# A change to a kernel

A Trainium2 kernel in raw Bass. Each change is traced through the code before it is run; then its result is given, and at the end why.

## The inputs

From the reference program:

~~~python
kernel_name = 'mk_cond_resid_d4_seqx_r4_c012d0'
~~~

The reference program's inputs, by name, type and shape:

~~~text
x: float32 [64, 64, 512]
itok_B_0_15: int32 [64]
itok_B_0_6: int32 [64]
itok_Bx257_0_4111: int32 [64, 257]
itok_B_37_3939: int32 [64]
itok_B_0_7: int32 [64]
fside_8xS_0: float32 [8, 64]
L0_cond_W: float32 [16, 512, 512]
L0_cond_b: float32 [16, 512]
L1_cond_W: float32 [512, 512]
L1_cond_A: float32 [8, 16, 512]
L1_cond_Bm: float32 [8, 512, 16]
L1_cond_scalings: float32 [8]
L2_cond_Wq: float32 [512, 512]
L2_cond_Wk: float32 [256, 512]
L2_cond_Wv: float32 [256, 512]
L2_cond_Wo: float32 [512, 512]
L2_cond_q_norm_scale: float32 [64]
L2_cond_k_norm_scale: float32 [64]
L2_cond_k_blocks: float32 [4112, 4, 16, 64]
L2_cond_v_blocks: float32 [4112, 4, 16, 64]
L3_cond_weights: float32 [8, 64, 64]
~~~

## The kernel

This version passes the check below. Parts that the changes do not touch are left out, as marked.

~~~python
import concourse.bass as bass
from concourse import mybir
from contextlib import ExitStack
F32 = mybir.dt.float32
F32R = mybir.dt.float32r
I32 = mybir.dt.int32
ALU = mybir.AluOpType
ACT = mybir.ActivationFunctionType
AX = mybir.AxisListType
NB, T, D = 64, 64, 512
P = 128
DC = D // P
NP = NB // 2
NE, NA, RANK, NS = 16, 8, 16, 8
H, G, HD = 8, 4, 64
GP = G // 2
# ... lines 17 to 19 left out
KVD = 2 * G * HD
# ... lines 21 to 42 left out
KV_EARLY = 4
PACE = 3
PV_INCS = 1
WARM, WARM_X, WARM_T, WARM_Q, WARM_KEYS = 9, 6, 6, 24, 26
OWN = P
BANK = 512
S0 = (0, 3 * BANK - NK, NK, 3 * BANK - 2 * NK)
PLACE = (0, 1, 3, 2)
XT0 = 4 * DC * D
ROT0 = XT0 + 2 * DC * P
TAB0 = ROT0 + 3 * 12 * HD
CS0 = TAB0 + 2 * 2 * 4 * 32
def build(nc, a):
    ctx = ExitStack()
    with ctx:
        def sb(name, shape, dt=F32, scope=ctx):
            return scope.enter_context(nc.sbuf_tensor(name, shape, dt))
        def sem(name):
            return ctx.enter_context(nc.semaphore(name))
# ... lines 62 to 68 stand in the diff
        ident = sb("ident", [P, P])
        iota = sb("iota", [P, WIN])
        gains = sb("gains", [P, 2, 4, 32])
        reals = sb("reals", [P, REALS])
        fcols, mrow, run_row, scaling = (reals[:, c0:c1] for c0, c1 in zip(REAL_COLS, REAL_COLS[1:]))
        gain_in = reals[:, REAL_COLS[4]:].rearrange("p (w d) -> p w d", w=2)
        numbers = sb("numbers", [P, 1 + NB], I32)
        own_len, kvl_row = numbers[:, 0:1], numbers[:, 1:]
        ids_sb = sb("ids_sb", [1, 4, NB], I32)
        neg_half = sb("neg_half", [P, 12])
        first_key = sb("first_key", [P, NB])
        odd_i = sb("odd_i", [P, NB], I32)
        odd = sb("odd", [P, NB])
        beyond = sb("beyond", [P, NB])
        idx = sb("idx", [P, NB, 4], I32)
        scol = sb("scol", [P, 24])
        icol = sb("icol", [P, 16], I32)
        win_i = sb("win_i", [P, 2, WSLOT], I32)
        win_f = sb("win_f", [P, 2, WSLOT])
# ... lines 88 to 104 left out
        ring = sb("ring", [P, KV_SLOTS * 3 * KVD])
# ... lines 106 to 111 left out
        x_in = sb("x_in", [P, 2, D])
        bias_in = sb("bias_in", [P, 2, D])
        xb = x_in
        x1 = sb("x1", [P, 2, D])
        x2 = sb("x2", [P, 2, D])
        sq = sb("sq", [P, 12, HD])
        ss = sb("ss", [P, 2, 12])
        rms = sb("rms", [P, 2, 12])
        q_rot = sb("q_rot", [P, 2, D])
        kv_out = sb("kv_out", [P, 2, KVD])
        q_t = sb("q_t", [P, 2, 2, DC, T])
        stage = sb("stage", [P, DC * (2 * D + KVD)])
        w1_stage = stage[:, 0:DC * D].rearrange("p (c n) -> p c n", c=DC)
        wqkv_stage = stage[:, DC * D:].rearrange("p (c n) -> p c n", c=DC)
        wo_stage = w1_stage
        tok_row = stage[:, 0:NRUN * BLK].rearrange("p (r o) -> p r o", o=BLK)
        with ExitStack() as first:
            w1_hi, w1_lo = (sb(n, [P, DC, D], F32R, first) for n in ("w1_hi", "w1_lo"))
            wqkv_hi, wqkv_lo = (sb(n, [P, DC, D + KVD], F32R, first) for n in ("wqkv_hi", "wqkv_lo"))
# ... lines 131 to 137 stand in the diff
            x1t_hi, x1t_lo, x2t_hi, x2t_lo = (sb(n, [P, DC, P], F32R, first) for n in ("x1t_hi", "x1t_lo", "x2t_hi", "x2t_lo"))
        q_in = sb("q_in", [P, 4, GP, P])
        wo_hi, wo_lo = (sb(n, [P, DC, D], F32R) for n in ("wo_hi", "wo_lo"))
        kt = sb("kt", [P, 2, GP, T + NK])
        big = sb("big", [P, 2 * 2 * G * NK])
        sm = big[:, 0:2 * G * NK].rearrange("p (s g n) -> p s g n", s=2, g=G)
        prob = big[:, 2 * G * NK:].rearrange("p (s n) -> p s n", s=2)
        mask = sb("mask", [P, 2, T + NK])
        neg_max = sb("neg_max", [P, 2, G])
        row_sum = sb("row_sum", [P, 2, G])
        recip = sb("recip", [P, 2, G])
        pt = sb("pt", [P, 2, 2, 2, P])
        pt2 = sb("pt2", [P, 2, P])
        ot_hi, ot_lo = (sb(n, [P, 2, DC, P], F32R) for n in ("ot_hi", "ot_lo"))
        x2_in, x3, x4 = x_in, bias_in, x1
        bd = sb("bd", [P, 2, P])
        sbias = sb("sbias", [P, 2, 1])
        banks = ctx.enter_context(nc.psum_tensor("banks", [P, 8 * BANK], F32))
        ps = [banks[:, BANK * i:BANK * (i + 1)] for i in range(8)]
        ps_l0, ps_t2, ps_t3, ps_t1, ps_q, ps_kv, ps_la, ps_l1 = ps
        ps_s = [banks[:, n:n + NK] for n in S0]
        ps_kt, ps_pt, ps_pt2, ps_x = ps[3], ps[4:6], ps[6][:, 0:GP * P], ps[7]
        ps_o = [ps[4 + p][:, 0:P] for p in range(GP)]
        o_view = banks[:, 4 * BANK:6 * BANK].rearrange("p (g n) -> p g n", g=GP)[:, :, 0:P].rearrange("p g (c t) -> p g c t", t=T)
# ... lines 162 to 169 left out
        rows_ready, idx_t, idx_ready = sem("rows_ready"), sem("idx_t"), sem("idx_ready")
        ld_in = [sem(f"ld_in{i}") for i in range(2)]
        ld_xt = [sem(f"ld_xt{i}") for i in range(2)]
        ld_w0 = [sem(f"ld_w0{i}") for i in range(4)]
        ld_first, ld_rope = sem("ld_first"), sem("ld_rope")
        l0_done, t1_done, la_done, h_done = sem("l0_done"), sem("t1_done"), sem("la_done"), sem("h_done")
        t2_done, qkv_done, t3_done = sem("t2_done"), sem("qkv_done"), sem("t3_done")
        x1_ready, x2_ready = sem("x1_ready"), sem("x2_ready")
        ld_pb = [sem(f"ld_pb{i}") for i in range(2)]
        pa_ready, pb_hi_ready, pb_ready, pb_set = sem("pa_ready"), sem("pb_hi_ready"), sem("pb_ready"), sem("pb_set")
        xa_hi_ready, xa_ready = sem("xa_hi_ready"), sem("xa_ready")
        ss_ready, ab_ready = sem("ss_ready"), sem("ab_ready")
        wo_hi_ready, wo_lo_ready, othi_ready = sem("wo_hi_ready"), sem("wo_lo_ready"), sem("othi_ready")
        w_hi_ready, w1_lo_ready, wqkv_lo_ready = sem("w_hi_ready"), sem("w1_lo_ready"), sem("wqkv_lo_ready")
        x1hi_ready, x1lo_ready, x2hi_ready, x2lo_ready = (sem(n) for n in ("x1hi_ready", "x1lo_ready", "x2hi_ready", "x2lo_ready"))
        x1t_ready, qt_ready, sqv_ready = sem("x1t_ready"), sem("qt_ready"), sem("sqv_ready")
        xb_ready, tab_ready, rms_a, rms_ready = sem("xb_ready"), sem("tab_ready"), sem("rms_a"), sem("rms_ready")
        rot_sum, rot_ready = sem("rot_sum"), sem("rot_ready")
        kv_done, sqk_ready, v_ready, k_last, q_last = (sem(n) for n in ("kv_done", "sqk_ready", "v_ready", "k_last", "q_last"))
# ... lines 189 to 195 stand in the diff
        s_shared, s_done, kt_done, pt_done, pv_done = sem("s_shared"), sem("s_done"), sem("kt_done"), sem("pt_done"), sem("pv_done")
        wo_done, l3_done = sem("wo_done"), sem("l3_done")
        ld_mask = sem("ld_mask")
        mask_ready, sm_ready, recip_ready = sem("mask_ready"), sem("sm_ready"), sem("recip_ready")
        pt0_ready, pt1_ready, pt2_ready, ot_ready = sem("pt0_ready"), sem("pt1_ready"), sem("pt2_ready"), sem("ot_ready")
        x3_ready, x4_ready = sem("x3_ready"), sem("x4_ready")
        e_ready, kt_ready, prob_ready = sem("e_ready"), sem("kt_ready"), sem("prob_ready")
        st_out = [sem(f"st_out{i}") for i in range(2)]
        SMALL_DMAS = 2
        IN_DMAS = 5
        TOK_PARTS = 4
        PAIR_DMAS = 5
        def loop(eng, step, slots, first, end, last):
            for n in range(first):
                step(n, n // slots, n % slots)
            with eng.Fori(first // slots, last // slots) as j:
                for s in range(slots):
                    step(j * slots + s, j, s)
            for n in range(last, end):
# ... lines 215 to 218 left out
        def on(n, lag, count):
            return not isinstance(n, int) or 0 <= n - lag < count
        def wait(eng, semaphore, value):
            if not isinstance(value, int) or value > 0:
                eng.wait_ge(semaphore, value)
# ... lines 224 to 230 left out
        def _(sp):
# ... lines 232 to 234 left out
            def load_in(k, j, s):
# ... lines 236 to 238 left out
                sp.dma_start(xt[:, s, :, :], a["xt"][bass.ds(k, 1)].rearrange("o p c t -> (o p) c t")).then_inc(ld_xt[s], 16)
                for h in range(2):
                    e = sp.value_load(ids_sb[0:1, 0, bass.ds(k * 2 + h, 1)], min_val=0, max_val=NE - 1)
                    sp.dma_start(w0[:, 2 * s + h, :], a["w0"][bass.ds(e, 1)].rearrange("o p n -> (o p) n")).then_inc(
                        ld_w0[2 * s + h], 16)
                    if h == 0:
                        sp.dma_start(x_in[:, s, :], a["x"][bass.ds(k, 1)].rearrange("o p d -> (o p) d")).then_inc(ld_in[s], 16)
                    sp.dma_start(bias_in[T * h:T * h + T, s, :], a["b0"][bass.ds(e, 1)].rearrange(
                        "o d -> (o d)").partition_broadcast(T)).then_inc(ld_in[s], 16)
                    p0 = sp.value_load(ids_sb[0:1, 2, bass.ds(k * 2 + h, 1)], min_val=0, max_val=NSLOT * BLK - T)
                    sp.dma_start(cs[T * h:T * h + T, s, :], a["rope"][bass.ds(p0, T), :]).then_inc(ld_in[s], 16)
            def load_first():
                half = DC * D // 2
                expert = []
                for h in range(2):
                    expert.append(sp.value_load(ids_sb[0:1, 0, h:h + 1], min_val=0, max_val=NE - 1))
                    sp.dma_start(w0[:, h, 0:half], a["w0"][bass.ds(expert[h], 1), :, 0:half].rearrange("o p n -> (o p) n")).then_inc(
                        ld_first, 16)
                for h in range(2):
                    sp.dma_start(w0[:, h, half:], a["w0"][bass.ds(expert[h], 1), :, half:].rearrange("o p n -> (o p) n")).then_inc(
                        ld_w0[h], 16)
                sp.dma_start(x_in[:, 0, :], a["x"][0]).then_inc(ld_in[0], 16)
                for h in range(2):
                    sp.dma_start(bias_in[T * h:T * h + T, 0, :], a["b0"][bass.ds(expert[h], 1)].rearrange(
# ... lines 263 to 269 left out
                for h in range(2):
                    p0 = sp.value_load(ids_sb[0:1, 2, h:h + 1], min_val=0, max_val=NSLOT * BLK - T)
                    sp.dma_start(cs[T * h:T * h + T, 0, :], a["rope"][bass.ds(p0, T), :]).then_inc(ld_rope, 16)
            load_first()
            load_in(1, 0, 1)
            def phase_one(k, j, s):
                if on(k, 0, NP):
                    load_in(k, j, s)
                if on(k, 3, NP):
                    t = (s + 1) % 2
                    sp.wait_ge(x2_ready, k - 2)
                    sp.dma_start(x2_dram[bass.ds(k - 3, 1)].rearrange("o p d -> (o p) d"), x2[:, t, :]).then_inc(st_x2[t], 16)
                if on(k, 4, NP):
# ... lines 283 to 288 left out
                    sp.dma_start(new_rows[bass.ds((k - 4) * P, P), :], kv_out[:, s, :]).then_inc(st_kv[s], 16)
# ... lines 290 to 299 left out
            sp.dma_start(blk_row[:, :], blk_dram.rearrange("b n -> (b n)").partition_broadcast(P)).then_inc(runs_loaded, 16)
            sp.wait_ge(w1_lo_ready, 1)
            sp.wait_ge(wqkv_lo_ready, 2)
            n = NB // TOK_PARTS
            for i in range(TOK_PARTS):
                sp.dma_start(tok_row[:, n * RUNS * i:n * RUNS * (i + 1), :].rearrange("p r o -> p (r o)"),
                             tok_dram[n * i:n * (i + 1), :].rearrange("b n -> (b n)").partition_broadcast(P)).then_inc(runs_loaded, 16)
                phase_one(6 + i, 3 + i // 2, i % 2)
            with sp.Fori(5, NP // 2) as j:
                for s in range(2):
                    phase_one(j * 2 + s, j, s)
            sp.wait_ge(merged_ready, 1)
            sp.dma_start(wo_stage, a["wo"]).then_inc(ld_wo, 16)
            for k in range(NP, NP + 4):
                phase_one(k, k // 2, k % 2)
            for s in range(2):
                sp.wait_ge(st_q[s], (NP // 2 - s) * 16)
                sp.wait_ge(st_x2[s], NP // 2 * 16)
            sp.wait_ge(pool_set, 3)
# ... lines 319 to 335 stand in the diff
                        sp.wait_ge(x4_ready, k + 1 + i)
                        sp.dma_start(a["out"][bass.ds(k, 1), :, n0:n1].rearrange("o p d -> (o p) d"), x4[:, t, n0:n1]).then_inc(st_out[t], 16)
                if s % 2 == 0 and on(b, 2, NB):
                    k, t = (b // 2 if isinstance(b, int) else j * 2 + s // 2) - 1, 1 - s // 2
                    wait(sp, x4_ready, k - 1)
                    sp.dma_start(x2_in[:, t, :], x2_dram[bass.ds(k, 1)].rearrange("o p d -> (o p) d")).then_inc(ld_pair[t], 16)
                    for h in range(2):
                        u = sp.value_load(ids_sb[0:1, 1, bass.ds(k * 2 + h, 1)], min_val=0, max_val=NS - 1)
                        sp.dma_start(bd[T * h:T * h + T, t, T * h:T * h + T],
                                     a["w3"][bass.ds(u, 1)].rearrange("o c d -> (o c) d")).then_inc(ld_pair[t], 16)
                        sp.dma_start(sbias[T * h:T * h + T, t, :],
                                     a["b3"][bass.ds(u, 1)].rearrange("o d n -> (o d) n")).then_inc(ld_pair[t], 16)
            loop(sp, phase_two, 4, 8, NB + 6, NB - 4)
            for t in range(2):
                sp.wait_ge(st_out[t], (NP // 2 + (len(COLUMN_PARTS) - 1 if t == (NP - 1) % 2 else 0)) * 16)
                sp.wait_ge(st_kv[t], NP // 2 * 16)
            sp.wait_ge(writer_stored, 48)
            sp.wait_ge(none_stored, 16)
        @block.gpsimd
        def _(pool):
            nc.gpsimd.memset(none_i[:, :], NONE).then_inc(pool_set, 1)
            nc.gpsimd.memset(neg_half[:, :], -0.5).then_inc(pool_set, 1)
            nc.gpsimd.memset(pair_b[:, :, :], 0.0).then_inc(pb_set, 1)
            nc.gpsimd.memset(pair_a[:, :, :, :, ROLE_ROWS:], 0.0).then_inc(pb_set, 1)
            pool.wait_ge(win_idx_ready, 1)
            for w in range(2):
                pool.indirect_dma_start(out=win_i[:, w, :], out_offset=None, in_=a["windows"],
                                        in_offset=bass.IndirectOffsetOnAxis(ap=icol[:, 4 + w:5 + w], axis=0)).then_inc(win_loaded, 16)
            def store_writers():
                pool.wait_ge(none_stored, 16)
                pool.wait_ge(merged_ready, 1)
                for m in range(3):
                    n = P if m < 2 else NB
                    pool.indirect_dma_start(out=writer, out_offset=bass.IndirectOffsetOnAxis(ap=wr_idx[0:n, m:m + 1], axis=0),
                                            in_=merged_i[0:n, m, :], in_offset=None,
                                            bounds_check=NBLK - 1, oob_is_err=False).then_inc(writer_stored, 16)
            def load_writers(w0, w1):
                pool.wait_ge(writer_stored, 48)
                pool.wait_ge(cols_i, 1)
                for w in range(w0, min(w1, WHALF)):
                    pool.indirect_dma_start(out=table_i[:, w, :], out_offset=None, in_=writer,
                                            in_offset=bass.IndirectOffsetOnAxis(ap=win_both[:, w:w + 1], axis=0)).then_inc(
                                                table_loaded, 16)
            def sum_x_bias(k, j, s):
                pool.wait_ge(ld_in[s], IN_DMAS * 16 * (j + 1) - (2 * 16 if isinstance(s, int) and s == 0 else 0))
                nc.gpsimd.tensor_tensor(xb[:, s, :], x_in[:, s, :], bias_in[:, s, :], ALU.add).then_inc(xb_ready, 1)
            SIDE = {PREP_STEP + 3 * MERGE_PARTS: store_writers}
            for n in range(3):
                SIDE[PREP_STEP + 3 * MERGE_PARTS + 1 + n] = lambda n=n: load_writers(4 * n, 4 * n + 4)
            def phase_one(k, j, s):
                if on(k, 2, NP):
                    pool.wait_ge(ss_ready, k - 1)
                    nc.gpsimd.tensor_tensor(rms[:, s, :], ss[:, s, :], neg_half[:, :], ALU.pow).then_inc(rms_ready, 1)
                    pool.wait_ge(ab_ready, k - 1)
                    wait(pool, rot_ready, k - 2)
                    nc.gpsimd.tensor_tensor(rot[:, :, :], rot_a[:, :, :], rot_b[:, :, :], ALU.add).then_inc(rot_sum, 1)
                    pool.wait_ge(rot_sum, k - 1)
                    pool.wait_ge(rms_ready, k - 1)
                    wait(pool, t3_done, k - 3)
                    wait(pool, st_kv[s], 16 * (j - 1))
                    nc.gpsimd.tensor_tensor(q_rot[:, s, :].rearrange("p (g d) -> p g d", d=HD), rot[:, 0:8, :],
# ... lines 397 to 406 stand in the diff
                        pool.wait_ge(ld_rope, 2 * 16)
# ... lines 408 to 413 stand in the diff
            pool.wait_ge(gains_ready, 1)
            def gather_old(b):
                s = b % KV_SLOTS
                if b >= KV_SLOTS:
                    pool.wait_ge(pv_done, PV_INCS * (b - KV_SLOTS + 1))
                if s == ROT0 // (3 * KVD) and b < KV_SLOTS:
                    pool.wait_ge(q_last, 1)
                n = b - KV_AHEAD - PACE + 1
                if n >= 0:
                    pool.wait_ge(s_done, G * n + 2)
                pool.indirect_dma_start(out=kv[:, s, 0:PAIR, :].rearrange("p c n -> p (c n)"), out_offset=None, in_=old_pairs,
                                        in_offset=bass.IndirectOffsetOnAxis(ap=idx[:, b, 0:1], axis=0)).then_inc(g_old[s], 16)
            def gather_first():
                pool.wait_ge(idx_ready, 1)
                pool.wait_ge(l0_done, NP)
                for b in range(KV_EARLY):
                    gather_old(b)
            SIDE[NP - 1] = gather_first
            loop(pool, phase_one, 2, 4, NP + 1, PREP_STEP)
# ... lines 433 to 437 left out
            pool.wait_ge(h_done, NP)
# ... lines 439 to 443 left out
            def gather_new(b):
                s = b % KV_SLOTS
                n = b - PACE
                if n == 0:
                    pool.wait_ge(s_done, G)
                if n > 0:
                    pool.wait_ge(pt_done, 3 * n)
                pool.indirect_dma_start(out=kv[0:OWN, s, 2, :], out_offset=None, in_=new_rows,
                                        in_offset=bass.IndirectOffsetOnAxis(ap=idx[0:OWN, b, 3:4], axis=0)).then_inc(g_new[s], 16)
                pool.wait_ge(g_old[s], 16 * (b // KV_SLOTS + 1))
                for c in range(2):
                    if n >= 0 and c == 0:
                        pool.wait_ge(kt_done, 2 * n + 4)
                    if n == -1 and c == 1:
                        pool.wait_ge(s_done, 1)
                    if n >= 0 and c == 1:
                        pool.wait_ge(prob_ready, G * n + 2)
                    pool.indirect_dma_start(out=kv[:, s, c, :], out_offset=None, in_=new_rows,
                                            in_offset=bass.IndirectOffsetOnAxis(ap=idx[:, b, 1 + c:2 + c], axis=0),
# ... lines 463 to 471 left out
        def _(pe):
# ... lines 473 to 475 left out
            def warm_up(count):
                for _ in range(count):
                    nc.tensor.matmul(ps_l1[:, 0:P], none_i[:, 0:P].bitcast(F32), none_i[:, P:2 * P].bitcast(F32), start=True, stop=True)
# ... lines 479 to 562 left out
            def phase_one(k, j, s):
# ... lines 564 to 589 left out
                if not (isinstance(k, int) and k == 1):
                    project_inputs(k, s)
                if on(k, 2, NP):
                    transpose_queries(k, s)
                if isinstance(k, int) and k == NP:
                    pe.wait_ge(x1_ready, NP)
                    keep_warm(WARM_Q)
                if on(k, 0, NP):
                    if isinstance(k, int) and k < 2:
                        adapt_down(k, s)
                    wait(pe, x2_ready, k)
                    if isinstance(k, int) and k == 0:
                        pe.wait_ge(w_hi_ready, 1)
                        pe.wait_ge(w1_lo_ready, 1)
                    pe.wait_ge(x1hi_ready, k + 1)
                    pe.wait_ge(x1lo_ready, k + 1)
                    for x_part, w_part in ((x1t_hi, w1_hi), (x1t_hi, w1_lo), (x1t_lo, w1_hi)):
                        for c in range(DC):
                            nc.tensor.matmul(ps_l1[:, :], x_part[:, c, :], w_part[:, c, :],
# ... lines 609 to 615 stand in the diff
            pe.wait_ge(ab_ready, NP)
            pe.wait_ge(sqv_ready, NP)
            pe.wait_ge(qt_ready, NP)
            own_kt = ps_kt[:, 0:T + NK].rearrange("p (n t) -> p n t", t=T)[:, 0::5, :]
            def transpose_keys(b, j, s, p):
                if p == 0:
                    pe.wait_ge(g_old[s], 16 * (j + 1))
                    pe.wait_ge(g_new[s], 48 * (j + 1))
                wait(pe, kt_ready, 2 * b + p)
                for c in range(2):
                    nc.tensor.transpose(ps_kt[:, T + c * P:T + (c + 1) * P], kv[:, s, c, p * P:(p + 1) * P], ident[:, :])
                last = nc.tensor.transpose(own_kt, kv[:, s, 2, p * P:(p + 1) * P], ident[:, :])
                last.then_inc(kt_done, 1)
            keep_warm(WARM_KEYS)
            for p in range(GP):
                transpose_keys(0, 0, 0, p)
            def phase_two(b, j, s):
                r = (s - 1) % KV_SLOTS
                first_half, second_half = s % 2 == 1 and on(b, 3, NB), s % 2 == 0 and on(b, 4, NB)
# ... lines 635 to 641 stand in the diff
                        r0, k0 = HD * (g % 2), T * (1 - PLACE[g] % 2)
                        return nc.tensor.matmul(banks[:, S0[g] + n0:S0[g] + n1], q_in[r0:r0 + HD, s % 4, g // 2, :],
                                                kt[r0:r0 + HD, s % 2, g // 2, k0 + n0:k0 + n1], start=True, stop=True)
                    piece(2, BANK - NK, NK).then_inc(s_shared, 1)
                    piece(1, 0, NK).then_inc(s_done, 1)
                    piece(0, 0, NK).then_inc(s_done, 1)
                    piece(3, P, NK)
                    piece(2, 0, BANK - NK).then_inc(s_done, 1)
                    pe.wait_ge(s_shared, b + 1)
                    piece(3, 0, P).then_inc(s_done, 1)
                def transpose_probs():
                    pe.wait_ge(prob_ready, G * b)
                    wait(pe, pt2_ready, b - 1)
                    for p in range(GP):
                        last = nc.tensor.transpose(ps_pt2[:, p * P:(p + 1) * P], prob[:, r % 2, (5 * p + 2) * P:(5 * p + 3) * P], ident[:, :])
                    last.then_inc(pt_done, 1)
                    wait(pe, ot_ready, b - 1)
                    for p, copied in ((0, pt0_ready), (1, pt1_ready)):
                        wait(pe, copied, b - 1)
# ... lines 661 to 665 left out
                def values():
# ... lines 667 to 669 left out
                    for p in range(GP):
                        for c in range(2):
                            for q in range(2):
                                v0 = G * HD + (2 * p + q) * HD
                                nc.tensor.matmul(ps_o[p][HD * q:HD * q + HD, :], kv[:, r, c, v0:v0 + HD], pt[:, p, PLACE[2 * p + q] % 2, c, :],
                                                 start=(c == 0), stop=False, skip_group_check=True)
                    for q in range(2):
                        for p in range(GP):
                            v0, e = G * HD + (2 * p + q) * HD, PLACE[2 * p + q] % 2
# ... lines 679 to 723 left out
        def _(act):
# ... lines 725 to 728 left out
            def take_adapters(k, s):
                for h in range(2):
                    n = act.value_load(ids_sb[0:1, 3, bass.ds(k * 2 + h, 1)], min_val=0, max_val=NA - 1)
                    act.dma_start(pair_b[T * h:T * h + ROLE_ROWS, s, :], a["lb"][bass.ds(n, 1)].rearrange("o q d -> (o q) d")).then_inc(
                        ld_pb[s], 16)
                    last = nc.scalar.activation(
                        pair_a[:, s, h, :, 0:ROLE_ROWS].rearrange("p c (q r) -> p c q r", r=RANK),
                        lora_a[:, :, bass.ds(n * RANK, RANK)].unsqueeze(2).to_broadcast([P, DC, ROLES, RANK]), ACT.Copy,
                        scale=scaling[:, bass.ds(n, 1)])
                last.then_inc(pa_ready, 1)
            def round_adapters(k, j, s):
                act.wait_ge(ld_pb[s], 2 * 16 * (j + 1))
                wait(act, pb_ready, k)
                nc.scalar.activation(pair_b_hi[:, :], pair_b[:, s, :], ACT.Copy, scale=fcols[:, BPART:BPART + 1]).then_inc(pb_hi_ready, 1)
            act.wait_ge(ld_ids, 16)
            act.wait_ge(ld_small, 2 * 16)
            act.wait_ge(pb_set, 2)
            act.wait_ge(ld_la, 16)
            for k in range(2):
                take_adapters(k, k)
            round_adapters(0, 0, 0)
            def copy_queries(k, j, s):
                act.wait_ge(t3_done, k - 1)
                wait(act, st_q[s], 16 * j - 16)
                nc.scalar.activation(q_t[:, s, :, :, :], ps_t3[:, :].rearrange("p (c h t) -> p h c t", c=DC, h=2),
# ... lines 754 to 761 stand in the diff
                    act.wait_ge(t2_done, k)
                    wait(act, qkv_done, k - 1)
                    nc.scalar.activation(x2t_hi[:, :, :].rearrange("p c t -> p (c t)"), ps_t2[:, :], ACT.Copy).then_inc(x2hi_ready, 1)
                if on(k, 0, NP):
                    act.wait_ge(t1_done, k + 1)
                    wait(act, h_done, k)
                    nc.scalar.activation(x1t_hi[:, :, :].rearrange("p c t -> p (c t)"), ps_t1[:, :], ACT.Copy).then_inc(x1hi_ready, 1)
                    nc.scalar.activation(x1t[:, :, :].rearrange("p c t -> p (c t)"), ps_t1[:, :], ACT.Copy).then_inc(x1t_ready, 1)
                if on(k, 0, NP):
# ... lines 771 to 776 stand in the diff
                if isinstance(k, int) and k == 0:
                    act.wait_ge(ld_wkv, 2 * 16)
                    nc.scalar.activation(wqkv_hi[:, :, D:], wqkv_stage[:, :, D:], ACT.Copy).then_inc(w_hi_ready, 1)
                if isinstance(k, int) and k == NP:
                    act.wait_ge(kv_done, 1)
                    act.wait_ge(ss_ready, k - 1)
                    nc.scalar.activation(sq[:, 8:12, :].rearrange("p g d -> p (g d)"), ps_kv[:, 0:256], ACT.Square).then_inc(sqk_ready, 1)
                    act.wait_ge(st_kv[r], 16 * (j - 1 + s))
                    nc.scalar.activation(kv_out[:, r, 256:512], ps_kv[:, 256:512], ACT.Copy).then_inc(v_ready, 1)
                    act.wait_ge(qkv_done, k)
                    nc.scalar.activation(sq[:, 0:8, :].rearrange("p g d -> p (g d)"), ps_q[:, :], ACT.Square).then_inc(sqv_ready, 1)
                    copy_queries(k, j, s)
                    store_queries(k, s)
                elif on(k, 1, NP):
                    act.wait_ge(qkv_done, k)
                    wait(act, ss_ready, k - 1)
                    nc.scalar.activation(sq[:, 0:8, :].rearrange("p g d -> p (g d)"), ps_q[:, :], ACT.Square)
                    nc.scalar.activation(sq[:, 8:12, :].rearrange("p g d -> p (g d)"), ps_kv[:, 0:256], ACT.Square)
                    wait(act, st_kv[r], 16 * (j - 1 + s))
                    nc.scalar.activation(kv_out[:, r, 256:512], ps_kv[:, 256:512], ACT.Copy).then_inc(sqv_ready, 1)
# ... lines 797 to 804 stand in the diff
            act.wait_ge(ld_wo, 16)
            act.wait_ge(h_done, NP)
            act.wait_ge(qkv_done, NP)
            nc.scalar.activation(wo_hi[:, :, :], wo_stage, ACT.Copy).then_inc(wo_hi_ready, 1)
            phase_one(NP + 1, (NP + 1) // 2, (NP + 1) % 2)
            def copy_keys(b, s, p):
                act.wait_ge(kt_done, 2 * b + p + 1)
                wait(act, s_done, G * b - G if not isinstance(b, int) or b >= 2 else 0)
                nc.scalar.activation(kt[:, s % 2, p, :], ps_kt[:, 0:T + NK], ACT.Copy).then_inc(kt_ready, 1)
            for p in range(GP):
                copy_keys(0, 0, p)
            def phase_two(b, j, s):
                def exps(g):
                    act.wait_ge(sm_ready, G * b + g + 1)
                    wait(act, pt_done, 3 * b - 3)
                    nc.scalar.activation(prob[:, s % 2, PLACE[g] * NK:(PLACE[g] + 1) * NK], sm[:, s % 2, g, :], ACT.Exp, bias=neg_max[:, s % 2, g:g + 1],
                                         scale=-1.0, accum_out=row_sum[:, s % 2, g:g + 1]).then_inc(e_ready, 1)
                def copy_second():
                    act.wait_ge(pt_done, 3 * b)
                    wait(act, pv_done, b - 1)
                    nc.scalar.activation(pt[:, 1, :, :, :].rearrange("p q c t -> p (q c t)"), ps_pt[1][:, :], ACT.Copy).then_inc(pt1_ready, 1)
                def copy_own():
                    act.wait_ge(pt_done, 3 * b - 2)
                    nc.scalar.activation(pt2[:, :, :].rearrange("p q t -> p (q t)"), ps_pt2[:, 0:GP * P], ACT.Copy).then_inc(pt2_ready, 1)
# ... lines 829 to 831 left out
                early = 1 if s % 2 == 1 or ramp else G
# ... lines 833 to 840 left out
                if on(b, 0, NB):
                    for g in range(early, G):
# ... lines 843 to 845 left out
                if on(b, 1, NB):
# ... lines 847 to 850 left out
                    nc.scalar.activation(ot_hi[:, ((s - 1) % 4) // 2, :, T * h:T * h + T].rearrange("p (g c) t -> p g c t", g=GP),
# ... lines 852 to 854 left out
        def _(dve):
# ... lines 856 to 864 left out
            link(V.tensor_scalar(icol[:, 2:3], own_len, float(WIN), 0.0, ALU.subtract, ALU.max))
# ... lines 866 to 879 left out
            link(V.tensor_scalar(tmp1[:, :], mrow[:, :], scol[:, 3:4], None, ALU.subtract))
# ... lines 881 to 883 left out
            for h in range(2):
                link(V.tensor_scalar(xa_parts[T * h:T * h + T, T - T * h:P - T * h], mrow[T * h:T * h + T, 0:T], 0.0, None, ALU.mult))
# ... lines 886 to 889 left out
            link(V.tensor_tensor(first_key[:, :], first_key[:, :], odd[:, :], ALU.subtract))
# ... lines 891 to 937 left out
            def shift_rows(part):
                for i in range(3 * part, min(3 * part + 3, BITS - 1)):
# ... lines 940 to 942 left out
                    link(V.tensor_tensor(shifted[:, 0:size], src[:, 2 ** n:2 ** n + size], src[:, 0:size], ALU.subtract))
                    link(V.scalar_tensor_tensor(dst[:, 0:size], shifted[:, 0:size], bits[:, n:n + 1], src[:, 0:size], ALU.mult, ALU.add))
                if part == 2:
                    link(V.tensor_tensor(shifted[:, 0:T], rows[0][:, WIN - 1:NK - 1], rows[0][:, WIN:NK], ALU.subtract))
# ... lines 947 to 976 left out
                    out = kv_out[:, r, 0:256] if w else q_rot[:, r, :]
                    V.tensor_tensor(out.rearrange("p (g d) -> p g d", d=HD), rot[:, g0:g1, :],
                                    rms[:, r, g0:g1].unsqueeze(2).to_broadcast([P, n, HD]), ALU.mult).then_inc(k_last if w else q_last, 1)
                V.tensor_copy(scol[:, 7:8], scol[:, 3:4]).then_inc(ab_ready, 1)
            SIDE = {2: take_tables, ROW_STEP: make_rows, NP - 1: take_indices}
            for part in range(3):
                SIDE[ROW_STEP + 1 + part] = lambda part=part: shift_rows(part)
            for m in range(3):
                for part in range(MERGE_PARTS):
                    SIDE[PREP_STEP + MERGE_PARTS * m + part] = lambda m=m, part=part: merge_runs(m, part)
            def add_x1(k, s):
                dve.wait_ge(l0_done, k + 1)
                dve.wait_ge(xb_ready, k + 1)
                wait(dve, t1_done, k - 1)
                wait(dve, x2_ready, k - 1)
                V.tensor_tensor(x1[:, s, :], ps_l0[:, :], xb[:, s, :], ALU.add).then_inc(x1_ready, 1)
            def split_x2(k):
                dve.wait_ge(x2hi_ready, k)
                V.tensor_tensor(x2t_lo[:, :, :].rearrange("p c t -> p (c t)"), ps_t2[:, :],
# ... lines 996 to 1003 stand in the diff
                                wqkv_hi[:, :, D * i:D * i + D].bitcast(F32), ALU.subtract).then_inc(wqkv_lo_ready, 1)
            def phase_one(k, j, s):
                r = 1 - s
                if isinstance(k, int) and k == 1:
                    split_x2(k)
                    split_inputs(1)
                if on(k, 0, NP):
                    add_x1(k, s)
                if isinstance(k, int) and k == 0:
                    dve.wait_ge(w_hi_ready, 1)
                    V.tensor_tensor(w1_lo[:, :, :], w1_stage, w1_hi[:, :, :].bitcast(F32), ALU.subtract).then_inc(w1_lo_ready, 1)
                if on(k, 1, NP) and not (isinstance(k, int) and k == 1):
                    split_x2(k)
                if on(k, 0, NP):
                    dve.wait_ge(x1t_ready, k + 1)
                    V.tensor_tensor(x1t_lo[:, :, :], x1t[:, :, :], x1t_hi[:, :, :].bitcast(F32), ALU.subtract).then_inc(x1lo_ready, 1)
                if isinstance(k, int) and k in SIDE:
                    SIDE[k]()
                if on(k, 0, NP):
                    dve.wait_ge(xa_hi_ready, k + 1)
                    wait(dve, h_done, k)
                    for h in range(2):
# ... lines 1026 to 1031 stand in the diff
                    rotate_last(k, r)
                elif on(k, 1, NP):
                    dve.wait_ge(sqv_ready, k)
                    wait(dve, rms_ready, k - 2)
                    V.tensor_reduce(ss[:, r, :], sq[:, :, :], AX.X, ALU.add).then_inc(rms_a, 1)
                    dve.wait_ge(rms_a, k)
                    V.tensor_scalar(ss[:, r, :], ss[:, r, :], 1.0 / HD, EPS, ALU.mult, ALU.add).then_inc(ss_ready, 1)
                    dve.wait_ge(tab_ready, k)
                    wait(dve, rot_sum, k - 1)
                    for w, src, g0, n in ((0, ps_q, 0, 8), (1, ps_kv, 8, 4)):
                        u = src[:, 0:n * HD].rearrange("p (g d) -> p g d", d=HD)
                        t = tab[:, r, w, :, :]
                        V.tensor_tensor(rot_a[:, g0:g0 + n, :], u, t[:, 0:2, :].rearrange("p f n -> p (f n)").unsqueeze(1).to_broadcast(
                            [P, n, HD]), ALU.mult)
                        V.tensor_tensor(rot_b[:, g0:g0 + n, 0:32], u[:, :, 32:64], t[:, 2, :].unsqueeze(1).to_broadcast([P, n, 32]), ALU.mult)
                        last = V.tensor_tensor(rot_b[:, g0:g0 + n, 32:64], u[:, :, 0:32], t[:, 3, :].unsqueeze(1).to_broadcast([P, n, 32]),
                                               ALU.mult)
                    last.then_inc(ab_ready, 1)
                if on(k, 0, NP):
                    dve.wait_ge(h_done, k + 1)
# ... lines 1052 to 1059 stand in the diff
                wait(dve, sm_ready, G * b - G)
                V.tensor_copy(mask[:, s % 2, NK - 1:NK], beyond[:, bass.ds(b, 1)])
                V.tensor_scalar(mask[:, s % 2, T:NK - 1], iota[:, 0:WIN - 1], first_key[:, bass.ds(b, 1)], BIG,
                                ALU.is_lt, ALU.mult).then_inc(mask_ready, 1)
            dve.wait_ge(wo_hi_ready, 1)
            for c in range(DC):
                V.tensor_tensor(wo_lo[:, c, :], wo_stage[:, c, :], wo_hi[:, c, :].bitcast(F32), ALU.subtract).then_inc(wo_lo_ready, 1)
            dve.wait_ge(ld_late, 16)
            dve.wait_ge(ld_mask, 4 * 16)
            make_mask(0, 0)
            def phase_two(b, j, s):
                def copy_first():
                    dve.wait_ge(pt_done, 3 * b - 1)
                    wait(dve, pv_done, b - 1)
                    V.tensor_copy(pt[:, 0, :, :, :].rearrange("p q c t -> p (q c t)"), ps_pt[0][:, :]).then_inc(pt0_ready, 1)
                def split_outputs():
                    dve.wait_ge(othi_ready, b)
                    h, t = (s - 1) % 2, ((s - 1) % 4) // 2
                    o_lo, o_hi = (o[:, t, :, T * h:T * h + T].rearrange("p (g c) t -> p g c t", g=GP) for o in (ot_lo, ot_hi))
                    V.tensor_tensor(o_lo, o_view, o_hi.bitcast(F32), ALU.subtract).then_inc(ot_ready, 1)
                added, finished = s % 2 == 0 and on(b, 4, NB), s % 2 == 1 and on(b, 5, NB)
                pair, pair_s = (b // 2 if isinstance(b, int) else j * 2 + s // 2) - 2, s // 2
                def masked(g):
                    dve.wait_ge(s_done, G * b + G)
                    wait_alone(dve, "dve", e_ready, G * b + g - 2 * G + 1)
# ... lines 1085 to 1112 left out
                if on(b, 0, NB):
                    dve.wait_ge(e_ready, G * b + G)
                    wait(dve, prob_ready, G * b - G)
                    V.reciprocal(recip[:, s % 2, :], row_sum[:, s % 2, :]).then_inc(recip_ready, 1)
                    dve.wait_ge(recip_ready, b + 1)
                    for g in range(G):
# ... lines 1119 to 1125 left out
def kernel(x, itok_B_0_15, itok_B_0_6, itok_Bx257_0_4111, itok_B_37_3939, itok_B_0_7, fside_8xS_0, L0_cond_W, L0_cond_b,
# ... lines 1127 to 1138 left out
    wq = np.asarray(L2_cond_Wq).reshape(GP, 2, 2, HD, DC, P).transpose(5, 4, 0, 2, 1, 3)
    wo = np.asarray(L2_cond_Wo).reshape(D, GP, 2, 2, HD).transpose(2, 4, 1, 3, 0)
    kvrows = np.concatenate([np.asarray(t).transpose(0, 2, 1, 3).reshape(NBLK * BLK, G * HD)
                             for t in (L2_cond_k_blocks, L2_cond_v_blocks)], axis=1)
    arrays = {
# ... lines 1144 to 1153 left out
        "wk": A(np.asarray(L2_cond_Wk).reshape(G * HD, DC, P).transpose(2, 1, 0)),
        "wv": A(np.asarray(L2_cond_Wv).reshape(G * HD, DC, P).transpose(2, 1, 0)),
# ... lines 1156 to 1189 left out
    aps = {n: nc.dram_tensor("in_" + n, v.shape, mybir.dt.from_np(v.dtype), kind="ExternalInput").ap() for n, v in arrays.items()}
    aps["out"] = nc.dram_tensor("out", (NP, P, D), F32, kind="ExternalOutput").ap()
# ... lines 1192 to 1194 left out
~~~

## The check

Each version is built for the chip and then run in the instruction-level simulator with its race detector on. The run must end, and the outputs must be finite and agree with the reference within bounds. A version can fail by a data race, a semaphore race, a deadlock, NaN or inf, wrong values, a read of memory that it has not written, or a refusal by the build. The simulator fills memory that was never written with NaN and refuses most reads of bytes that still belong to an earlier tile. The race detector takes semaphore waits and drains, with what follows from them, as order. Queue order serves between TensorE's matmuls and transposes, except in the row-tile case below; on another engine it does not order a compute instruction's write after an earlier compute instruction's read, whatever the distance. It also counts as data races, when nothing orders them, two engines on one PSUM bank and 32-partition quadrant, reads included; two matmuls from different row tiles of one tiling mode into one bank and quadrant; and two Pool instructions in which different Q7 cores both read or both write the same 16 partitions, the cores being counted from each operand's start partition. A wait on an engine's compute instruction covers its earlier compute instructions. Most reads of SBUF or PSUM bytes last written under another tensor's name are refused, padding included.

## Change 1, to the kernel above

~~~diff
--- before.py
+++ after.py
@@ -62,7 +62,7 @@
         old_pairs = a["kvrows"].rearrange("(q r) n -> q (r n)", r=PAIR)
         new_rows = nc.dram_tensor("new_rows", (NB * T, KVD), F32).ap()
         x2_dram = nc.dram_tensor("x2_dram", (NP, P, D), F32).ap()
-        q_dram = nc.dram_tensor("q_dram", (NB, P, GP * P), F32).ap()
+        q_dram = nc.dram_tensor("q_dram", (NP, P, 2 * GP * P), F32).ap()
         writer = nc.dram_tensor("writer", (NBLK, BLK), I32).ap()
         tok_dram = nc.dram_tensor("tok_dram", (NB, RUNS * BLK), F32).ap()
         blk_dram = nc.dram_tensor("blk_dram", (NB, RUNS), F32).ap()
@@ -131,7 +131,8 @@
             lora_a = sb("lora_a", [P, DC, P], F32, first)
             pair_a = sb("pair_a", [P, 2, 2, DC, T], F32, first)
             pair_b = sb("pair_b", [P, 2, D], F32, first)
-            pair_b_hi, pair_b_parts = (sb(n, [P, D], F32R, first) for n in ("pair_b_hi", "pair_b_parts"))
+            pair_b_hi = sb("pair_b_hi", [P, D], F32R, first)
+            pair_b_parts = sb("pair_b_parts", [P, 2, D], F32R, first)
             xa_hi = sb("xa_hi", [P, T], F32R, first)
             xa_parts = sb("xa_parts", [P, P], F32R, first)
             x1t = sb("x1t", [P, DC, P], F32, first)
@@ -189,7 +190,7 @@
         st_x2 = [sem(f"st_x2{i}") for i in range(2)]
         st_kv = [sem(f"st_kv{i}") for i in range(2)]
         st_q = [sem(f"st_q{i}") for i in range(2)]
-        ld_q = [sem(f"ld_q{i}") for i in range(4)]
+        ld_q = [sem(f"ld_q{i}") for i in range(2)]
         ld_pair = [sem(f"ld_pair{i}") for i in range(2)]
         g_old = [sem(f"g_old{i}") for i in range(KV_SLOTS)]
         g_new = [sem(f"g_new{i}") for i in range(KV_SLOTS)]
@@ -319,17 +320,16 @@
             for s in range(2):
                 sp.dma_start(mask[:, s, 0:T], a["own"]).then_inc(ld_mask, 16)
                 sp.dma_start(mask[:, s, NK:], a["own"]).then_inc(ld_mask, 16)
-            def load_queries(b, s):
-                wait(sp, s_done, b * G - 3 * G if not isinstance(b, int) or b >= 4 else 0)
-                if isinstance(b, int) and b == NB - 2:
+            def load_queries(k, t):
+                if isinstance(k, int) and k == NP - 1:
                     sp.wait_ge(st_q[1], NP // 2 * 16)
-                sp.dma_start(q_in[:, s, :, :].rearrange("p g m -> p (g m)"),
-                             q_dram[bass.ds(b, 1)].rearrange("o p n -> (o p) n")).then_inc(ld_q[s], 16)
-            for b in range(2):
-                load_queries(b, b)
+                sp.dma_start(q_in[:, 2 * t:2 * t + 2, :, :].rearrange("p h g m -> p (h g m)"),
+                             q_dram[bass.ds(k, 1)].rearrange("o p n -> (o p) n")).then_inc(ld_q[t], 16)
+            load_queries(0, 0)
             def phase_two(b, j, s):
-                if on(b, -2, NB):
-                    load_queries(b + 2, (s + 2) % 4)
+                if s % 2 == 0 and on(b, -2, NB):
+                    wait(sp, s_done, G * b)
+                    load_queries((b // 2 if isinstance(b, int) else j * 2 + s // 2) + 1, 1 - s // 2)
                 if s % 2 == 0 and on(b, 6, NB):
                     k, t = (b // 2 if isinstance(b, int) else j * 2 + s // 2) - 3, 1 - s // 2
                     for i, (n0, n1) in enumerate(COLUMN_PARTS if is_last(k) else WHOLE):
@@ -397,10 +397,6 @@
                                             rms[:, s, 0:8].unsqueeze(2).to_broadcast([P, 8, HD]), ALU.mult)
                     nc.gpsimd.tensor_tensor(kv_out[:, s, 0:256].rearrange("p (g d) -> p g d", d=HD), rot[:, 8:12, :],
                                             rms[:, s, 8:12].unsqueeze(2).to_broadcast([P, 4, HD]), ALU.mult).then_inc(rot_ready, 1)
-                if isinstance(k, int) and k == 2:
-                    sum_x_bias(2, 1, 0)
-                if on(k, -1, NP) and not (isinstance(k, int) and k == 1):
-                    sum_x_bias(k + 1, j + s, 1 - s)
                 if on(k, 0, NP):
                     wait(pool, ab_ready, k - 1)
                     if isinstance(k, int) and k == 0:
@@ -408,6 +404,10 @@
                     nc.gpsimd.tensor_tensor(tab[:, s, :, :, :].rearrange("p w f n -> p w (f n)"),
                                             gains[:, :, :, :].rearrange("p w f n -> p w (f n)"),
                                             cs[:, s, :].unsqueeze(1).to_broadcast([P, 2, P]), ALU.mult).then_inc(tab_ready, 1)
+                if isinstance(k, int) and k == 2:
+                    sum_x_bias(2, 1, 0)
+                if on(k, -1, NP) and not (isinstance(k, int) and k == 1):
+                    sum_x_bias(k + 1, j + s, 1 - s)
                 if isinstance(k, int) and k in SIDE:
                     SIDE[k]()
             sum_x_bias(0, 0, 0)
@@ -609,7 +609,7 @@
                                              start=(c == 0 and x_part is x1t_hi and w_part is w1_hi), stop=False)
                     pe.wait_ge(xa_ready, k + 1)
                     pe.wait_ge(pb_ready, k + 1)
-                    nc.tensor.matmul(ps_l1[:, :], xa_parts[:, :], pair_b_parts[:, :], start=False, stop=True).then_inc(h_done, 1)
+                    nc.tensor.matmul(ps_l1[:, :], xa_parts[:, :], pair_b_parts[:, s, :], start=False, stop=True).then_inc(h_done, 1)
             loop(pe, phase_one, 2, 4, NP + 2, NP - 2)
             pe.wait_ge(idx_ready, 1)
             pe.wait_ge(x2_ready, NP)
@@ -635,7 +635,7 @@
                 pair = (b // 2 if isinstance(b, int) else j * (KV_SLOTS // 2) + s // 2) - (1 if s % 2 else 2)
                 pair_s = (s // 2 + s % 2) % 2
                 def scores():
-                    pe.wait_ge(ld_q[s % 4], 16 * (j * 2 + s // 4 + 1))
+                    pe.wait_ge(ld_q[s // 2 % 2], 16 * (j * 2 + s // 4 + 1))
                     wait(pe, sm_ready, G * b)
                     pe.wait_ge(kt_ready, 2 * b + 2)
                     def piece(g, n0, n1):
@@ -754,8 +754,8 @@
                                      ACT.Copy).then_inc(qt_ready, 1)
             def store_queries(k, s):
                 act.wait_ge(qt_ready, k - 1)
-                act.dma_start(q_dram[bass.ds(k * 2 - 4, 2)].rearrange("h p n -> p h n"),
-                              q_t[:, s, :, :, :].rearrange("p h c t -> p h (c t)")).then_inc(st_q[s], 16)
+                act.dma_start(q_dram[bass.ds(k - 2, 1)].rearrange("o p n -> (o p) n"),
+                              q_t[:, s, :, :, :].rearrange("p h c t -> p (h c t)")).then_inc(st_q[s], 16)
             def phase_one(k, j, s):
                 r = 1 - s
                 if on(k, 1, NP):
@@ -771,6 +771,8 @@
                     act.wait_ge(la_done, k + 1)
                     wait(act, xa_ready, k)
                     nc.scalar.activation(xa_hi[:, :], ps_la[:, 0:T], ACT.Copy, scale=fcols[:, XPART:XPART + 1]).then_inc(xa_hi_ready, 1)
+                if on(k, -1, NP):
+                    round_adapters(k + 1, j + s, 1 - s)
                 if isinstance(k, int) and k == 0:
                     act.wait_ge(ld_wq, 16)
                     nc.scalar.activation(wqkv_hi[:, :, 0:D], wqkv_stage[:, :, 0:D], ACT.Copy).then_inc(w_hi_ready, 1)
@@ -797,8 +799,6 @@
                 if on(k, 2, NP) and not (isinstance(k, int) and k == NP):
                     copy_queries(k, j, s)
                     store_queries(k, s)
-                if on(k, -1, NP):
-                    round_adapters(k + 1, j + s, 1 - s)
                 if on(k, -2, NP):
                     take_adapters(k + 2, s)
             loop(act, phase_one, 2, 4, NP + 1, NP - 2)
@@ -996,8 +996,8 @@
                                 x2t_hi[:, :, :].rearrange("p c t -> p (c t)").bitcast(F32), ALU.subtract).then_inc(x2lo_ready, 1)
             def split_adapters(k, s):
                 dve.wait_ge(pb_hi_ready, k + 1)
-                wait(dve, h_done, k)
-                V.tensor_tensor(pair_b_parts[:, :], pair_b[:, s, :], pair_b_hi[:, :].bitcast(F32), ALU.subtract).then_inc(pb_ready, 1)
+                wait(dve, h_done, k - 1)
+                V.tensor_tensor(pair_b_parts[:, s, :], pair_b[:, s, :], pair_b_hi[:, :].bitcast(F32), ALU.subtract).then_inc(pb_ready, 1)
             def split_inputs(i):
                 dve.wait_ge(w_hi_ready, 2 + i)
                 V.tensor_tensor(wqkv_lo[:, :, D * i:D * i + D], wqkv_stage[:, :, D * i:D * i + D],
@@ -1026,6 +1026,8 @@
                         t0, t1 = T * h, T * h + T
                         last = V.tensor_tensor(xa_parts[t0:t1, t0:t1], ps_la[t0:t1, 0:T], xa_hi[t0:t1, :].bitcast(F32), ALU.subtract)
                     last.then_inc(xa_ready, 1)
+                if on(k, -1, NP):
+                    split_adapters(k + 1, r)
                 if isinstance(k, int) and k == 0:
                     split_inputs(0)
                 if isinstance(k, int) and k == NP:
@@ -1052,8 +1054,6 @@
                     wait(dve, t2_done, k - 1)
                     wait(dve, st_x2[s], 16 * j)
                     V.tensor_tensor(x2[:, s, :], ps_l1[:, :], x1[:, s, :], ALU.add).then_inc(x2_ready, 1)
-                if on(k, -1, NP):
-                    split_adapters(k + 1, r)
             split_adapters(0, 0)
             loop(dve, phase_one, 2, 4, NP + 2, PREP_STEP)
             def make_mask(b, s):
~~~

### Trace

1. The hunks, in order.
 - `q_dram`: shape becomes (NP, P, 2·GP·P).
 - `pair_b_parts`: two slots of D, 2 KiB more per partition in scope `first`.
 - `ld_q`: two semaphores instead of four.
 - SP `load_queries(k, t)`: one load per pair into `q_in[:, 2t:2t+2]`, on even steps, after `wait(sp, s_done, G * b)`.
 - Pool `phase_one`: the two `sum_x_bias` calls move from before the `tab` multiply to after it.
 - PE: the last l1 matmul reads `pair_b_parts[:, s, :]`, and `scores` waits on `ld_q[s // 2 % 2]`.
 - ACT: `store_queries` writes one pair row, and `round_adapters(k + 1)` moves up, after `xa_hi`.
 - DVE: `split_adapters` writes its slot and waits `h_done` at k - 1; its call moves up, after `xa_ready`.

2. Query layout. `q_t[:, s]` is [P, 2, 4, 64], so 512 elements in order h, c, t. A `q_dram` row holds 2·2·128 = 512. The load writes h, g, m with g·m = 256 = c·t. Batch b = 2k + h therefore lands in slot 2(k % 2) + h = b % 4, and `scores` reads `q_in[..., s % 4, ...]`. The shapes and slots agree.

3. Does a pair load overwrite queries still being read? At b = 0 the wait value is 0 and k = 1 goes to slots 2 and 3, which are fresh. At b = 2, k = 2 and t = 0, so slots 0 and 1 are overwritten after `s_done` reaches 8. Each `scores` call adds four (`piece(1..)`, `piece(0..)`, the second part of `piece(2..)`, the last `piece(3..)`), so 8 means batches 0 and 1 are finished. In the middle, b = 4j + s with s = 2 gives k = 2j + 2 and t = 0, which matches k % 2. The last load is at b = 60: k = 31, t = 1, and b is a Python integer there because the loop ends at NB - 4 = 60. The line `sp.wait_ge(st_q[1], NP // 2 * 16)` therefore applies and covers the last store. Closed.

4. `ld_q` counts. In PE's numbering the pair's use of its slot is number j·2 + s//4, and the wait is 16 times that plus one. For b = 0, 1 that is `ld_q[0]` ≥ 16; for 2, 3 `ld_q[1]` ≥ 16; for 4, 5 `ld_q[0]` ≥ 32. The next load on a semaphore is issued only after `s_done` shows both `scores` calls of the old pair finished, so two loads never share a count in flight.

5. Could SP's stronger wait deadlock? At step b it needs `scores(b-1)`, whose queries were requested by step b - 2 at the latest (b is even, so the pair holding b - 2 and b - 1 was loaded at step b - 4). Printed work feeding `scores(b-1)` asks DVE to have finished `masked` of b - 2. On DVE at b - 2 the pair being added is b/2 - 3, whose `x2_in` is loaded at SP step b - 4. No cycle appears in printed lines; the omitted parts of `phase_two` are not judged.
 Correction to the request step: the pair b - 2, b - 1 has k = b/2 - 1, and step b' loads k = b'/2 + 1, so b' = b - 4 is right.

6. `pair_b_parts` slots. `split_adapters(k + 1, r)` writes slot 1 - s. That slot was last read by the matmul of k - 1, and `wait(dve, h_done, k - 1)` called with k + 1 gives `h_done` ≥ k, which covers it. PE at k waits `pb_ready` ≥ k + 1 and reads slot s, written by `split_adapters(k, ·)`. For k = 0, slot 0 comes from `split_adapters(0, 0)`; for k = 1, slot 1 comes from `split_adapters(1, 1)`. Writer and reader match.

7. The moved ACT and DVE calls. `round_adapters(k + 1)` waits `pb_ready` ≥ k + 1, signalled by `split_adapters(k)` in DVE's previous trip. DVE's `split_adapters(k + 1)` waits `pb_hi_ready` ≥ k + 2, signalled by that ACT instruction after `xa_hi`, before ACT's later waits. At k = 0, DVE's `split_inputs(0)` comes after it and ACT's `w_hi_ready` instruction follows `round_adapters(1)`; the chain runs forward. `take_adapters(k + 2)` still follows the `pb_ready` wait, so `pair_b[:, s]` has been read by then.

8. Space and overlay. The first scope grows by 2 KiB; the whole total cannot be formed because allocations at lines 88 to 104 are left out. By printed sizes `bd` (offset 63584 in the region) now lies over slot 1 of `pair_b_parts` (63488 to 65536). Pool waits `h_done` NP before the omitted lines 439 to 443, and SP waits `pool_set` 3 before loading. No fault is visible here.

9. The Pool move. Facts: `tab` for k reads `cs[:, s, :]`. For k ≥ 1 the bytes come from `load_in`, whose two `cs` DMAs increment `ld_in[s]`. The `tab` block itself waits only for `ab_ready` k - 1 and, at k == 0, `ld_rope`. Its order after the `cs` load therefore depends on `sum_x_bias`, whose first line is `pool.wait_ge(ld_in[s], ...)`.
 Trips by hand, new order:
 - k = 0: `tab(0)` after `ld_rope` ≥ 32; then `sum_x_bias(1, 0, 1)` waits `ld_in[1]` ≥ 80.
 - k = 1: `tab(1)` reads `cs[:, 1]`, covered by that wait. The condition `not (... k == 1)` skips `sum_x_bias(2)`.
 - k = 2: `tab(2)` reads `cs[:, 0]`, and only afterwards `sum_x_bias(2, 1, 0)` waits `ld_in[0]` ≥ 5·16·2 - 32 = 128.
 - k = 3: `sum_x_bias(3, 1, 1)` ran in trip 2, so `cs[:, 1]` is covered. From k = 3 on, trip k - 1 covers each.
 So trip 2 alone has lost its wait.

10. Does something else order `load_in(2)` before `tab(2)`? Pool waits earlier in trip 2 are `ss_ready` ≥ 1, `ab_ready` ≥ 1, `rot_sum` ≥ 1 and `rms_ready` ≥ 1; the `rot_ready`, `t3_done` and `st_kv` waits have values of zero or less. These signals concern pair 0, made in DVE's trip 1. DVE first needs pair 2's inputs in `add_x1(2)`, through `xb_ready` ≥ 3, which Pool itself signals after `tab(2)`. The `SIDE` entries start at `PREP_STEP` or later, and the integer trips before it number at least four, so they add no wait. Every printed wait on `ld_in[0]` at its second value is after the read. The Trainium skill's DMA page says data is known to have landed only when the full semaphore increment has arrived; SP merely having issued the load does not help.
 The finding: the `cs[T * h:T * h + T, s, :]` DMA writes of load 2 and Pool's read of `cs[:, 0, :]` in `tab(2)` are unordered.

11. Forecast. The one fault is step 9. The two accesses lack an order on every schedule, so the race detector should report the pair `cs` write against `cs` read at k = 2. If the DMA lands late, `tab` would also hold pair 0's angles and give wrong values, but that is possible rather than certain and comes later. The query, adapter and slot changes trace clean. A data race is expected first.

Verdict before the run: it fails with a data race (chance of passing: 4 in 100).

### Result

The version failed with a data race.

~~~text
RaceCondition: Single-core race (core 0)
READ(ring) without proper synchronization with prior op WRITE(ring) that updates ld_in0 to 96, but this READ only waited on ld_in0 >= 48. The prior op is SDMA packets on HWDGE queue of SP (qSPDynamicHW) engines 0,1,2,3,4,5,6,7,8,9,10,11,12,13,14,15 (#29 on engine 0).
Prior Instruction I-243 :  SP DMACopy out=[dt.float32@ring_set+12032:[[12288, 64], [1, 128]], R64[SP_bcreg0_lo:SP_bcreg0_hi]] in=[dt.float32@in_rope_set:R[SP_tmp_241][[128, 64], [1, 128]], R64[SP_bcreg0_lo:SP_bcreg0_hi]] queue=qSPDynamicHW mode=Copy oob_is_err=True cce_op=AluOpType.bypass single_packet=False ant_dge_precooked=False  update:S[ld_in0]+=16
Current Instruction I-1562 :  PL TensorTensor wait:S[ab_ready]>=1 out=[dt.float32@ring_set+11520:[[12288, 128], [1, 256]]] in=[dt.float32@gains_set:[[256, 128], [1, 256]], dt.float32@ring_set+12032:[[12288, 128], [0, 2], [1, 128]]] op=AluOpType.mult  update:S[tab_ready]++1
~~~

## Trying a fix

Step 9 found this fault. I-243 is load 2's `cs` write, which raises `ld_in0` to 96; I-1562 is `tab(2)` on Pool, covered only by the wait for 48 in `sum_x_bias(0, 0, 0)`. Only `sum_x_bias(2, 1, 0)`, with its wait for 128, has to come back before the multiply.

~~~diff
--- before.py
+++ after.py
@@ -398,4 +398,6 @@
                     nc.gpsimd.tensor_tensor(kv_out[:, s, 0:256].rearrange("p (g d) -> p g d", d=HD), rot[:, 8:12, :],
                                             rms[:, s, 8:12].unsqueeze(2).to_broadcast([P, 4, HD]), ALU.mult).then_inc(rot_ready, 1)
+                if isinstance(k, int) and k == 2:
+                    sum_x_bias(2, 1, 0)
                 if on(k, 0, NP):
                     wait(pool, ab_ready, k - 1)
@@ -405,6 +407,4 @@
                                             gains[:, :, :, :].rearrange("p w f n -> p w (f n)"),
                                             cs[:, s, :].unsqueeze(1).to_broadcast([P, 2, P]), ALU.mult).then_inc(tab_ready, 1)
-                if isinstance(k, int) and k == 2:
-                    sum_x_bias(2, 1, 0)
                 if on(k, -1, NP) and not (isinstance(k, int) and k == 1):
                     sum_x_bias(k + 1, j + s, 1 - s)
~~~

Pool now waits for `ld_in[0]` at 48 + 80 = 128 before `tab(2)`, as it did before the change. Every later `tab(k)` is covered by the sum issued in trip k - 1, and `tab(k)` brings no wait that its trip has not already made. No count or space changes. The remaining risk is a second fault that this early race hid, in the paired query loads or the space shared by `bd` and `pair_b_parts`; both trace clean in printed lines. Chance of passing: 87 in 100.

The patched version passed the check.

The run confirms that restoring the wait for 128 ahead of `tab(2)` cures the fault; the patched version was not run on a chip. It gives up only the moved position of the `k == 2` call; the `k + 1` call stays below the multiply. The forecast's "brings no wait that its trip has not already made" fails at k = 0, where the `ld_rope` wait now precedes `sum_x_bias(1, 0, 1)`, harmlessly.

## Why change 1 failed

The deciding rule is from the Trainium skill's DMA page: data has landed only at the full semaphore increment. Before the change the `k == 2` call stood above the multiply, so Pool's own wait for load 2 protected its read of `cs`. On a chip, Pool could read old or half-written rope rows, giving wrong rotations (not run), so the harm is real.

The trace in hindsight. The forecast was right and by the true cause. Step 9 decided it, with "So trip 2 alone has lost its wait", and step 10 showed that no other printed wait orders the load. One remark in step 10 is wrong without effect: `rms_ready` and `rot_sum` are signalled by Pool itself in trip 2, not by DVE in trip 1, and they order nothing about the load. Step 10's remark on `SIDE` rests on the left-out values of `PREP_STEP` and `MERGE_PARTS`; the result shows that no such entry ordered the read. The patched version keeps the query, adapter and slot edits, which settles steps 5 and 8 for the simulator; the left-out overlay lines stay unread.

To carry over. When a call that contains a semaphore wait is moved past a neighbour on the same engine, check which reads and writes of that neighbour relied on the wait, by hand for each unrolled trip where a guard such as `k == 1` or `k == 2` shifts the call.
